# Filler transposes on the tensor engine to keep it busy through the start-up sequence of a fused decoder layer

A Trainium2 kernel in raw Bass, reviewed for correctness before it was run.

## The reference

~~~python
import numpy as np
import jax
import jax.numpy as jnp
def _softmax(x, axis=-1):
    return jax.nn.softmax(x, axis=axis)
def _gelu(x):
    return jax.nn.gelu(x, approximate=True)
def _silu(x):
    return jax.nn.silu(x)
def _sigmoid(x):
    return jax.nn.sigmoid(x)
def _layernorm(x, axis=-1, eps=1e-05):
    m = jnp.mean(x, axis=axis, keepdims=True)
    v = jnp.var(x, axis=axis, keepdims=True)
    return (x - m) / jnp.sqrt(v + eps)
def _scatter_add(tgt, idx, src, axis=0):
    return tgt.at[idx].add(src)
def _segment_sum(src, seg, n):
    return jax.ops.segment_sum(src, seg, n)
kernel_name = 'mk_decoder_postln_d1_seqx_r4_d3e54d'
def setup_inputs(seed: int=0):
    np.random.seed(seed)
    _w = jnp.asarray
    def _rec_inputs():
        import jax
        import jax.numpy as jnp
        _rk = jax.random.key(seed)
        x = 0.0001212 + 1 * jax.random.normal(jax.random.fold_in(_rk, 1), (8, 256, 512), jnp.float32)
        _lenS = 256 - jax.random.randint(jax.random.fold_in(_rk, 7), (8,), 0, max(1, 256 // 4) + 1, jnp.int32)
        _lenS2 = 256 - jax.random.randint(jax.random.fold_in(_rk, 8), (8,), 0, max(1, 256 // 4) + 1, jnp.int32)
        _ctx_2048P = jax.random.normal(jax.random.fold_in(_rk, 11), (8, 16, 512), jnp.float32)
        _ctx_2048c = jax.random.dirichlet(jax.random.fold_in(_rk, 511), 0.3 * jnp.ones((16,), jnp.float32), (8, 256))
        _ctx_2048t = jnp.einsum('bsk,bkd->bsd', _ctx_2048c, _ctx_2048P)
        _ctx_2048t = _ctx_2048t * jax.lax.rsqrt(jnp.mean(jnp.square(_ctx_2048t)) + 1e-12) * 0.953939
        ctx_2048 = 0.000173663 + 1.0001 * (_ctx_2048t + 0.3 * jax.random.normal(jax.random.fold_in(_rk, 611), (8, 256, 512), jnp.float32))
        return (x, ctx_2048)
    x, ctx_2048 = _rec_inputs()
    def _L0_attn_setup():
        import jax, jax.numpy as jnp
        import numpy as np
        EPS = 1e-05
        def _linear_scan(a, b):
            def combine(c1, c2):
                a1, b1 = c1
                a2, b2 = c2
                return (a2 * a1, a2 * b1 + b2)
            _, h = jax.lax.associative_scan(combine, (a, b), axis=1)
            return h
        key = jax.random.key(seed)
        ks = jax.random.split(key, 6)
        B, S, D = (4, 1024, 512)
        scale = 1.0 / np.sqrt(D)
        x = jax.random.normal(ks[0], (B, S, D), dtype=jnp.float32)
        Wi = jax.random.normal(ks[1], (D, D), dtype=jnp.float32) * scale
        Wf = jax.random.normal(ks[2], (D, D), dtype=jnp.float32) * scale
        Wg = jax.random.normal(ks[3], (D, D), dtype=jnp.float32) * scale
        w_norm = jnp.ones((D,), dtype=jnp.float32)
        Wo = jax.random.normal(ks[4], (D, D), dtype=jnp.float32) * scale
        return {'x': x, 'Wi': Wi, 'Wf': Wf, 'Wg': Wg, 'w_norm': w_norm, 'Wo': Wo}
    _L0_attn_all = _L0_attn_setup()
    _L0_attn_in = {k: v for k, v in _L0_attn_all.items() if k in ('Wi', 'Wf', 'Wg', 'w_norm', 'Wo')}
    del _L0_attn_all
    def _L0_xattn_setup():
        import jax, jax.numpy as jnp
        import numpy as np
        B_DIM, T_DIM, C_DIM = (16, 256, 512)
        def _wkv(w, u, k, v):
            Bn, Tn, Cn = k.shape
            NEG_INF = jnp.float32(-1e+38)
            def step(carry, kv_t):
                p, q, o = carry
                kt, vt = kv_t
                no = jnp.maximum(o, u + kt)
                A = jnp.exp(o - no)
                E = jnp.exp(u + kt - no)
                y = (A * p + E * vt) / (A * q + E)
                no2 = jnp.maximum(w + o, kt)
                A2 = jnp.exp(w + o - no2)
                E2 = jnp.exp(kt - no2)
                return ((A2 * p + E2 * vt, A2 * q + E2, no2), y)
            init = (jnp.zeros((Bn, Cn), k.dtype), jnp.zeros((Bn, Cn), k.dtype), jnp.full((Bn, Cn), NEG_INF, k.dtype))
            kT = jnp.moveaxis(k, 1, 0)
            vT = jnp.moveaxis(v, 1, 0)
            _, yT = jax.lax.scan(step, init, (kT, vT))
            return jnp.moveaxis(yT, 0, 1)
        key = jax.random.key(seed)
        k1, k2, k3, k4 = jax.random.split(key, 4)
        w = -jnp.exp(jax.random.normal(k1, (C_DIM,), jnp.float32))
        u = jax.random.normal(k2, (C_DIM,), jnp.float32)
        k = jax.random.normal(k3, (B_DIM, T_DIM, C_DIM), jnp.float32)
        v = jax.random.normal(k4, (B_DIM, T_DIM, C_DIM), jnp.float32)
        return {'B': B_DIM, 'T': T_DIM, 'C': C_DIM, 'w': w, 'u': u, 'k': k, 'v': v}
    _L0_xattn_all = _L0_xattn_setup()
    _L0_xattn_in = {k: v for k, v in _L0_xattn_all.items() if k in ('w', 'u')}
    del _L0_xattn_all
    def _L0_ffn_setup():
        import jax, jax.numpy as jnp
        import numpy as np
        QMAX = 127.0
        EPS = 1e-08
        def _quant_dequant(v, axis):
            scale = jnp.max(jnp.abs(v), axis=axis, keepdims=True) / QMAX
            scale = jnp.maximum(scale, EPS)
            q = jnp.clip(jnp.round(v / scale), -QMAX, QMAX)
            return q * scale
        def _ste(v, axis):
            return v + jax.lax.stop_gradient(_quant_dequant(v, axis) - v)
        key = jax.random.key(seed)
        k1, k2, k3 = jax.random.split(key, 3)
        H, I = (512, 1408)
        x = jax.random.normal(k1, (4, 512, H), dtype=jnp.float32)
        w_gate_up = jax.random.normal(k2, (2 * I, H), dtype=jnp.float32) * H ** (-0.5)
        w_down = jax.random.normal(k3, (H, I), dtype=jnp.float32) * I ** (-0.5)
        return {'x': x, 'w_gate_up': w_gate_up, 'w_down': w_down}
    _L0_ffn_all = _L0_ffn_setup()
    _L0_ffn_in = {k: v for k, v in _L0_ffn_all.items() if k in ('w_gate_up', 'w_down')}
    del _L0_ffn_all
    return {'x': x, 'ctx_2048': ctx_2048, 'L0_attn_Wi': _L0_attn_in['Wi'], 'L0_attn_Wf': _L0_attn_in['Wf'], 'L0_attn_Wg': _L0_attn_in['Wg'], 'L0_attn_w_norm': _L0_attn_in['w_norm'], 'L0_attn_Wo': _L0_attn_in['Wo'], 'L0_xattn_w': _L0_xattn_in['w'], 'L0_xattn_u': _L0_xattn_in['u'], 'L0_ffn_w_gate_up': _L0_ffn_in['w_gate_up'], 'L0_ffn_w_down': _L0_ffn_in['w_down']}
def reference(x, ctx_2048, L0_attn_Wi, L0_attn_Wf, L0_attn_Wg, L0_attn_w_norm, L0_attn_Wo, L0_xattn_w, L0_xattn_u, L0_ffn_w_gate_up, L0_ffn_w_down):
    import jax
    import jax.numpy as jnp
    def _L0_attn_ref(x, Wi, Wf, Wg, w_norm, Wo):
        import jax, jax.numpy as jnp
        import numpy as np
        EPS = 1e-05
        def _linear_scan(a, b):
            def combine(c1, c2):
                a1, b1 = c1
                a2, b2 = c2
                return (a2 * a1, a2 * b1 + b2)
            _, h = jax.lax.associative_scan(combine, (a, b), axis=1)
            return h
        i = jnp.einsum('bsd,ed->bse', x, Wi)
        f = jnp.einsum('bsd,ed->bse', x, Wf)
        g = jnp.einsum('bsd,ed->bse', x, Wg)
        logf = jax.nn.log_sigmoid(f)
        a = jnp.exp(logf)
        b = jax.nn.silu(i) * (1.0 - a)
        h = _linear_scan(a, b)
        xg = h * (g * jax.nn.sigmoid(g))
        var = jnp.mean(jnp.square(xg), axis=-1, keepdims=True)
        y = xg * jax.lax.rsqrt(var + EPS) * w_norm
        return jnp.einsum('bse,de->bsd', y, Wo)
    def _L0_xattn_ref(B, T, C, w, u, k, v):
        import jax, jax.numpy as jnp
        import numpy as np
        B_DIM, T_DIM, C_DIM = (16, 256, 512)
        def _wkv(w, u, k, v):
            Bn, Tn, Cn = k.shape
            NEG_INF = jnp.float32(-1e+38)
            def step(carry, kv_t):
                p, q, o = carry
                kt, vt = kv_t
                no = jnp.maximum(o, u + kt)
                A = jnp.exp(o - no)
                E = jnp.exp(u + kt - no)
                y = (A * p + E * vt) / (A * q + E)
                no2 = jnp.maximum(w + o, kt)
                A2 = jnp.exp(w + o - no2)
                E2 = jnp.exp(kt - no2)
                return ((A2 * p + E2 * vt, A2 * q + E2, no2), y)
            init = (jnp.zeros((Bn, Cn), k.dtype), jnp.zeros((Bn, Cn), k.dtype), jnp.full((Bn, Cn), NEG_INF, k.dtype))
            kT = jnp.moveaxis(k, 1, 0)
            vT = jnp.moveaxis(v, 1, 0)
            _, yT = jax.lax.scan(step, init, (kT, vT))
            return jnp.moveaxis(yT, 0, 1)
        return _wkv(w, u, k, v)
    def _L0_ffn_ref(x, w_gate_up, w_down):
        import jax, jax.numpy as jnp
        import numpy as np
        QMAX = 127.0
        EPS = 1e-08
        def _quant_dequant(v, axis):
            scale = jnp.max(jnp.abs(v), axis=axis, keepdims=True) / QMAX
            scale = jnp.maximum(scale, EPS)
            q = jnp.clip(jnp.round(v / scale), -QMAX, QMAX)
            return q * scale
        def _ste(v, axis):
            return v + jax.lax.stop_gradient(_quant_dequant(v, axis) - v)
        I = w_down.shape[1]
        xq = _ste(x, axis=-1)
        w1q = _ste(w_gate_up, axis=-1)
        gate_up = jnp.einsum('bsh,oh->bso', xq, w1q)
        gate, up = (gate_up[..., :I], gate_up[..., I:])
        h = jax.nn.silu(gate) * up
        hq = _ste(h, axis=-1)
        w2q = _ste(w_down, axis=-1)
        return jnp.einsum('bsi,oi->bso', hq, w2q)
    x = _layernorm(x + _L0_attn_ref(x, L0_attn_Wi, L0_attn_Wf, L0_attn_Wg, L0_attn_w_norm, L0_attn_Wo), axis=-1)
    x = _layernorm(x + _L0_xattn_ref(8, 256, 512, L0_xattn_w, L0_xattn_u, x, ctx_2048), axis=-1)
    x = _layernorm(x + _L0_ffn_ref(x, L0_ffn_w_gate_up, L0_ffn_w_down), axis=-1)
    return x
_drawn_inputs = setup_inputs
def setup_inputs(seed=0):
    import zlib
    import numpy as np
    out = dict(_drawn_inputs(seed))
    spreads = {'L0_attn_w_norm': (1.0, 0.2)}
    factors = {}
    for name, (base, spread) in spreads.items():
        noise = np.random.default_rng([zlib.crc32(name.encode()), seed]).standard_normal(out[name].shape)
        drawn = base * np.exp(spread * noise) if base else spread * noise
        out[name] = jnp.asarray(drawn.astype(out[name].dtype))
    for name, factor in factors.items():
        out[name] = (out[name] * factor).astype(out[name].dtype)
    return out
~~~

## The kernel before

This version passed the check below.

Parts that the change does not touch are left out, as marked.

~~~python
import concourse.bass as bass
from concourse import mybir
from contextlib import ExitStack
F32 = mybir.dt.float32
F32R = mybir.dt.float32r
F16 = mybir.dt.float16
BF16 = mybir.dt.bfloat16
ALU = mybir.AluOpType
ACT = mybir.ActivationFunctionType
AX = mybir.AxisListType
P = 128
BATCHES, T, D, I = 8, 256, 512, 1408
DB = D // P
TB = T // P
IB = I // P
TILES = BATCHES * TB
EPS = 1e-5
QMAX = 127.0
QEPS = 1e-8
HALF = 1536.0
ROUND = float(3 * 2 ** 22 + 0x6600)
CHUNKS = [(0, 512), (512, 512), (1024, I - 1024)]
NC = len(CHUNKS)
PARTS = [(0, (IB + 1) // 2), ((IB + 1) // 2, IB // 2)]
UP_LOADS = 2 * IB // 2
LOADS = UP_LOADS + DB
RING = 3
ROWS = 2 * IB + DB
SPREADS = [(0, IB, 6), (IB, 2 * IB, UP_LOADS), (2 * IB, ROWS, LOADS)]
PROJ = 6
U_CAP, U_FREE = 72.0, 16.0
def decoder_layer(nc, xT, x, cT, wfT, wiT, wgT, w_norm, woT, w, u, w_gate_up, w_down, out,
                  scratch):
    ctx = ExitStack()
    with ctx:
        def sb(name, shape, dt=F32):
            return ctx.enter_context(nc.sbuf_tensor(name, shape, dt))
        def sem(name):
            return ctx.enter_context(nc.semaphore(name))
# ... lines 40 to 45 left out
        identity = sb("identity", [P, P])
        identity16 = sb("identity16", [P, P], F16)
        ones = sb("ones", [P, DB])
        minus_ones = sb("minus_ones", [P, DB])
# ... lines 50 to 122 left out
        proj_ps = ctx.enter_context(nc.psum_tensor("proj_ps", [P, 2, 512], F32))
        turn_ps = ctx.enter_context(nc.psum_tensor("turn_ps", [P, 1024], F32))
        slot_ps = ctx.enter_context(nc.psum_tensor("slot_ps", [P, 2, 1024], F32))
        turn_feat = turn_ps[:, :].rearrange("p (c t) -> p c t", c=DB)
        turn_tok = turn_ps[:, :].rearrange("p (b d) -> p b d", b=TB)
        turn_16 = turn_ps[:, 0:512].bitcast(F16).rearrange("p (c t) -> p c t", c=DB)
        sumsq_ps = turn_ps[:, 512:512 + TB]
        def slot_16(s, n):
            return slot_ps[:, s, 0:n // 2].bitcast(F16)
        def part_16(s, part):
            n = PARTS[part][1] * P
            return slot_ps[:, s, part * 512:part * 512 + n // 2].bitcast(F16)
        def blocks(t, h):
            return t[:, h * (DB // 2):(h + 1) * (DB // 2), :]
        def flat_half(t, h):
            return blocks(t, h).rearrange("p c t -> p (c t)")
        def low_halves(ap):
            return ap.bitcast(F16)[:, 0::2]
        def flat(t):
            return t[:, :, :].rearrange("p c t -> p (c t)")
# ... lines 143 to 151 left out
        OUT_PROJ = 3
# ... lines 153 to 188 left out
        forget_ready = sem("forget_ready")
        inp_ready = sem("inp_ready")
        forget_cut = sem("forget_cut")
        h_ready = sem("h_ready")
        xg_ready = sem("xg_ready")
        xg_high_ready = sem("xg_high_ready")
        xg_low_ready = sem("xg_low_ready")
# ... lines 196 to 217 left out
        den_ready = sem("den_ready")
        num_ready = sem("num_ready")
        first_ready = sem("first_ready")
        ln_ready = sem("ln_ready")
# ... lines 222 to 265 left out
        def _(sp):
            def load_xT(b):
                wait(sp, h_ready, b)
                sp.dma_start(forget[:, :, :], xT[b]).then_inc(xT_loaded, 16)
            def load_x(b):
# ... lines 271 to 312 left out
            def iteration(b):
                load_xT(b + 2)
                load_c(b + 1)
                store(b * TB - 2, b - 1, 0)
                load_x(b + 2)
                store(b * TB - 1, b - 1, 1)
            load_rows(0)
            load_half((0, 0))
            load_xT(0)
            load_columns()
            load_half((0, 1))
            load_half((1, 0))
            load_rows(1)
            load_half((1, 1))
            load_rows(2)
            load_half((2, 0))
            load_half((2, 1))
            load_rows(3)
            load_x(0)
            load_rows(4)
            load_half((OUT_PROJ, 0))
            load_rows(5)
            load_half((OUT_PROJ, 1))
            load_xT(1)
            for q in range(6, 8):
                load_rows(q)
            store_scales(0)
            load_rows(8)
            load_c(0)
            for q in range(9, 13):
                load_rows(q)
            spread_scales(0)
            load_x(1)
            store_scales(1)
            load_xT(2)
            for q in range(13, 15):
                load_rows(q)
            store_scales(2)
            spread_scales(1)
            spread_scales(2)
            load_c(1)
            load_x(2)
            with sp.Fori(1, BATCHES - 2) as b:
                iteration(b)
            load_c(7)
            store(10, 5, 0)
            store(11, 5, 1)
            store(12, 6, 0)
            store(13, 6, 1)
            store(14, 7, 0)
            store(15, 7, 1)
            for par in range(2):
                sp.wait_ge(out_stored[par], 16 * BATCHES)
        @block.tensor
        def _(pe):
            def product(out, pairs):
                terms = [(a, b) for a, _, b, _ in pairs]
                terms += [(al, b) for _, al, b, _ in pairs]
                terms += [(a, bl) for a, _, _, bl in pairs]
                for i, (a, b) in enumerate(terms):
                    last = nc.tensor.matmul(out, a, b, start=(i == 0), stop=(i == len(terms) - 1))
                return last
            def project(b, k):
                m, half = k // 2, k % 2
                if k == 0:
                    pe.wait_ge(x_high_ready, b + 1)
                    pe.wait_ge(x_low_ready, b + 1)
                if isinstance(b, int) and b == 0:
                    pe.wait_ge(half_high, 2 * m + 2)
                    if m == 0:
                        pe.wait_ge(f_low, 2)
                    else:
                        pe.wait_ge(ig_low, 2 * m)
                if k < 2:
                    wait(pe, z1_ready, b * TB - TB + k + 1)
                else:
                    pe.wait_ge(proj_read, b * PROJ + k - 1)
                for j in range(2):
                    e = slice((half * 2 + j) * P, (half * 2 + j + 1) * P)
                    last = product(proj_ps[:, k % 2, j * T:(j + 1) * T],
                                   [(proj_high[:, m, d, e], proj_low[:, m, d, e],
                                     x_high[:, d, :], x_low[:, d, :]) for d in range(DB)])
                last.then_inc(proj_done, 1)
            def sum_squares(b):
                pe.wait_ge(sq_sum_ready, b + 1)
                if isinstance(b, int) and b == 0:
                    pe.wait_ge(consts_ready, 1)
                wait(pe, z2_ready, 2 * b)
                for t in range(TB):
                    last = nc.tensor.matmul(sumsq_ps[:, t:t + 1], sq[:, 0, t * P:(t + 1) * P],
                                            ones[:, 0:1], start=True, stop=True)
                last.then_inc(sumsq_done, 1)
            def project_out(b, t):
                if isinstance(b, int) and b == 0:
                    pe.wait_ge(half_high, 2 * OUT_PROJ + 2)
                    pe.wait_ge(wo_low_ready, 2)
                pe.wait_ge(xg_high_ready, b + 1)
                pe.wait_ge(xg_low_ready, b + 1)
                pe.wait_ge(proj_read, b * PROJ + 5 + t)
                tok = slice(t * P, (t + 1) * P)
                product(proj_ps[:, t, :],
                        [(xg_high[:, e, tok], xg_low[:, e, tok], wo_high[:, e, :],
                          wo_low[:, e, :]) for e in range(DB)]).then_inc(wo_done, 1)
            def turn_keys(b, h):
                pe.wait_ge(x1_ready, b * TB + TB)
                pe.wait_ge(msq_ready, b + 1)
                wait(pe, xq_ready, b)
                for t in range(TB):
                    for c in range(2 * h, 2 * h + 2):
                        last = nc.tensor.transpose(turn_feat[:, c, t * P:(t + 1) * P],
                                                   x1[:, t, c * P:(c + 1) * P], identity[:, :])
                last.then_inc(k_turned, 1)
            def turn_values(b, h):
                pe.wait_ge(y_ready, 2 * b + 2)
                pe.wait_ge(first_ready, b + 1)
                pe.wait_ge(msq_ready, b + 1)
                for t in range(TB):
                    for c in range(2 * h, 2 * h + 2):
                        last = nc.tensor.transpose(turn_tok[:, t, c * P:(c + 1) * P],
                                                   num[:, c, t * P:(t + 1) * P], identity[:, :])
                last.then_inc(y_turned, 1)
            def turn_inputs(b):
                pe.wait_ge(x2_rounded, 2 * b + 2)
                pe.wait_ge(z2_ready, 2 * b + 2)
                for c in range(DB):
                    for t in range(TB):
                        last = nc.tensor.transpose(turn_16[:, c, t * P:(t + 1) * P],
                                                   low_halves(z2[:, t, c * P:(c + 1) * P]),
                                                   identity16[:, :])
                last.then_inc(xq_turned, 1)
            def mlp_up(b, par, t, chunks=range(NC)):
                n = b * TB + t
                for c in chunks:
                    at, width = CHUNKS[c]
                    s = (t + c) % 2
                    if isinstance(n, int) and n == 1 and c < 2:
                        pe.wait_ge(mlp_read, c + 2)
                    if c == 0:
                        if t == 0:
                            pe.wait_ge(xq_ready, b + 1)
                        if isinstance(n, int) and n == 0:
                            pe.wait_ge(rows_kept, LOADS)
                        wait(pe, hq_ready, 2 * n - 2)
                    elif c == 1:
                        wait(pe, down_read, n - 1)
                    else:
                        pe.wait_ge(mlp_read, n * NC + 1)
                    for half in range(2):
                        for d in range(DB):
                            last = nc.tensor.matmul(
                                slot_ps[:, s, half * 512:half * 512 + width],
                                xqT[:, par, d, t * P:(t + 1) * P],
                                w1q[:, d, half * I + at:half * I + at + width],
                                start=(d == 0), stop=(d == DB - 1))
                    last.then_inc(mlp_done, 1)
            def chunks_read(n):
                return (min(n + 2, TILES) if isinstance(n, int) else n + 2) * NC
            def turn_hidden(n, t, part):
                s = (t + 1 + NC) % 2
                if isinstance(n, int) and n == TILES - 1:
                    pe.wait_ge(down_read, n)
                pe.wait_ge(hid_rounded, 2 * n + part + 1)
                pe.wait_ge(mlp_read, chunks_read(n) - 1)
                first, count = PARTS[part]
                for i in range(count):
                    last = nc.tensor.transpose(part_16(s, part)[:, i * P:(i + 1) * P],
                                               low_halves(hid_buf(t)[:, (first + i) * P:
                                                                     (first + i + 1) * P]),
                                               identity16[:, :])
                last.then_inc(hq_turned, 1)
            def mlp_down(n, t):
                s = (t + NC) % 2
                pe.wait_ge(mlp_read, chunks_read(n))
                for part, (first, count) in enumerate(PARTS):
                    pe.wait_ge(hq_ready, 2 * n + part + 1)
                    for i in range(first, first + count):
                        last = nc.tensor.matmul(slot_ps[:, s, 0:D], hqT[:, i, :], w2q[:, i, :],
                                                start=(i == 0), stop=(i == IB - 1))
                last.then_inc(down_done, 1)
            def turn_rows(q):
                pe.wait_ge(rows_rounded, q + 1)
                wait(pe, rows_kept, q - 1)
                r = ring[:, q % RING, :]
                if q < UP_LOADS:
                    o = slot_16(q % 2, 2 * D).rearrange("p (d a o) -> p d a o", d=DB, a=2)
                    for a in range(2):
                        for d in range(DB):
                            last = nc.tensor.transpose(
                                o[:, d, a, :], low_halves(r[:, a * D + d * P:a * D + (d + 1) * P]),
                                identity16[:, :])
                else:
                    for i in range(IB):
                        last = nc.tensor.transpose(slot_16(q % 2, I)[:, i * P:(i + 1) * P],
                                                   low_halves(r[:, i * P:(i + 1) * P]),
                                                   identity16[:, :])
                last.then_inc(rows_turned, 1)
            def warm_up():
                for _ in range(24):
                    nc.tensor.transpose(proj_ps[:, 0, 0:P // 2].bitcast(F16), identity16[:, :],
                                        identity16[:, :])
            def iteration(b, par):
                n = b * TB
                mlp_up(b, par, 0, [0])
                mlp_up(b, par, 0, [1])
                turn_keys(b + 1, 0)
                turn_keys(b + 1, 1)
                mlp_up(b, par, 0, [2])
                project(b + 2, 0)
                project(b + 2, 1)
                project(b + 2, 2)
                turn_hidden(n - 1, 1, 0)
                turn_hidden(n - 1, 1, 1)
                project(b + 2, 3)
                mlp_down(n - 1, 1)
                mlp_up(b, par, 1, [0])
                project(b + 2, 4)
                project(b + 2, 5)
                mlp_up(b, par, 1, [1])
                mlp_up(b, par, 1, [2])
                turn_values(b + 1, 0)
                turn_values(b + 1, 1)
                turn_hidden(n, 0, 0)
                turn_hidden(n, 0, 1)
                project_out(b + 2, 0)
                sum_squares(b + 2)
                project_out(b + 2, 1)
                mlp_down(n, 0)
                turn_inputs(b + 1)
            pe.wait_ge(identity_ready, 1)
            warm_up()
            turn_rows(0)
            warm_up()
            project(0, 0)
            project(0, 1)
            turn_rows(1)
            project(0, 2)
            turn_rows(2)
            project(0, 3)
            project(0, 4)
            project(0, 5)
            for q in range(3, 6):
                turn_rows(q)
            project_out(0, 0)
            sum_squares(0)
            project_out(0, 1)
            turn_rows(6)
            project(1, 0)
            for q in range(7, 9):
                turn_rows(q)
            turn_keys(0, 0)
            turn_keys(0, 1)
            project(1, 1)
            turn_rows(9)
            project(1, 2)
            project(1, 3)
            project(1, 4)
            project(1, 5)
            turn_values(0, 0)
            for q in range(10, 12):
                turn_rows(q)
            turn_values(0, 1)
            project_out(1, 0)
            sum_squares(1)
            turn_rows(12)
            project_out(1, 1)
            project(2, 0)
            for q in range(13, 15):
                turn_rows(q)
            project(2, 1)
            turn_inputs(0)
            project(2, 2)
            turn_keys(1, 0)
            mlp_up(0, 0, 0, [0])
            turn_keys(1, 1)
            mlp_up(0, 0, 0, [1])
            project(2, 3)
            mlp_up(0, 0, 0, [2])
            project(2, 4)
            project(2, 5)
            turn_values(1, 0)
            turn_values(1, 1)
            mlp_up(0, 0, 1, [0])
            mlp_up(0, 0, 1, [1])
            project_out(2, 0)
            project_out(2, 1)
            mlp_up(0, 0, 1, [2])
            sum_squares(2)
            turn_hidden(0, 0, 0)
            turn_hidden(0, 0, 1)
            turn_inputs(1)
            mlp_down(0, 0)
            iteration(1, 1)
            with pe.Fori(2, BATCHES - 2, 2) as b:
                iteration(b, 0)
                iteration(b + 1, 1)
            mlp_up(6, 0, 0, [0])
            turn_keys(7, 0)
            turn_keys(7, 1)
            mlp_up(6, 0, 0, [1])
            mlp_up(6, 0, 0, [2])
            turn_hidden(11, 1, 0)
            turn_hidden(11, 1, 1)
            mlp_down(11, 1)
            mlp_up(6, 0, 1, [0])
            turn_values(7, 0)
            turn_values(7, 1)
            mlp_up(6, 0, 1, [1])
            mlp_up(6, 0, 1, [2])
            turn_hidden(12, 0, 0)
            turn_hidden(12, 0, 1)
            mlp_down(12, 0)
            turn_inputs(7)
            mlp_up(7, 1, 0, [0])
            mlp_up(7, 1, 0, [1])
            mlp_up(7, 1, 0, [2])
            turn_hidden(13, 1, 0)
            turn_hidden(13, 1, 1)
            mlp_down(13, 1)
            mlp_up(7, 1, 1, [0])
            mlp_up(7, 1, 1, [1])
            mlp_up(7, 1, 1, [2])
            turn_hidden(14, 0, 0)
            turn_hidden(14, 0, 1)
            mlp_down(14, 0)
            turn_hidden(15, 1, 0)
            turn_hidden(15, 1, 1)
            mlp_down(15, 1)
        @block.scalar
        def _(act):
            def read_projection(b, k):
                m = k // 2
                e = slice(k % 2 * 2, k % 2 * 2 + 2)
                act.wait_ge(proj_done, b * PROJ + k + 1)
                if m == 1:
                    wait(act, x1_ready, b * TB)
                if m == 2:
                    wait(act, sumsq_done, b)
                src = proj_ps[:, k % 2, :].rearrange("p (e t) -> p e t", e=2)
                dst = (forget, inp, gate)[m]
                if m == 0:
                    nc.scalar.activation(dst[:, e, :], src, ACT.Tanh, bias=zero_bias[:, :],
                                         scale=0.5).then_inc(proj_read, 1)
                else:
                    nc.scalar.activation(dst[:, e, :], src, ACT.Silu,
                                         bias=zero_bias[:, :]).then_inc(proj_read, 1)
            def forget_gate(b):
                act.wait_ge(proj_read, b * PROJ + 2)
                nc.scalar.activation(forget[:, :, :], forget[:, :, :], ACT.Identity,
                                     bias=gate_bias[:, :], scale=0.5).then_inc(forget_ready, 1)
            def split_x(b):
                act.wait_ge(xT_loaded, b * 16 + 16)
                wait(act, proj_done, b * PROJ)
                nc.scalar.activation(x_high[:, :, :], forget[:, :, :], ACT.Identity,
                                     bias=zero_bias[:, :]).then_inc(x_high_ready, 1)
            def split_states(b):
                act.wait_ge(xg_ready, b + 1)
                wait(act, wo_done, b * TB)
                nc.scalar.activation(xg_high[:, :, :], inp[:, :, :], ACT.Identity,
                                     bias=zero_bias[:, :]).then_inc(xg_high_ready, 1)
            def split_half(k):
                m, half = k
                act.wait_ge(half_loaded[k], 16)
                if m == OUT_PROJ:
                    act.wait_ge(cols_loaded, 48)
                    for j in range(2):
                        e = 2 * half + j
                        last = nc.scalar.activation(wo_high[:, e, :], staging[k][:, j, :],
                                                    ACT.Identity, bias=zero_bias[:, :],
                                                    scale=w_norm_col[:, e:e + 1])
                else:
                    last = nc.scalar.activation(proj_high[:, m, 2 * half:2 * half + 2, :],
                                                staging[k], ACT.Identity, bias=zero_bias[:, :])
                last.then_inc(half_high, 1)
            def square(b):
                act.wait_ge(xg_ready, b + 1)
                nc.scalar.activation(sq[:, :, :], inp[:, :, :], ACT.Square,
                                     bias=zero_bias[:, :]).then_inc(sq_ready, 1)
            def exponential(b, h):
                act.wait_ge(k_turned, 2 * b + h + 1)
                wait(act, xq_turned, b)
                if isinstance(b, int) and b == 0:
                    act.wait_ge(biases_ready, 2)
                    act.wait_ge(ig_low, 4)
                for c in range(2 * h, 2 * h + 2):
                    last = nc.scalar.activation(num[:, c, :], turn_feat[:, c, :], ACT.Exp,
                                                bias=key_bias[:, c:c + 1])
                last.then_inc(e_copy_ready, 1)
                for c in range(2 * h, 2 * h + 2):
                    last = nc.scalar.activation(turn_feat[:, c, :], turn_feat[:, c, :], ACT.Exp,
                                                bias=key_bias[:, c:c + 1])
                last.then_inc(e_ready, 1)
            def logarithm(b, h):
                act.wait_ge(den_ready, 2 * b + h + 1)
                nc.scalar.activation(blocks(turn_feat, h), blocks(den, h), ACT.Ln,
                                     bias=zero_bias[:, :]).then_inc(ln_ready, 1)
            def reciprocal(b, h):
                act.wait_ge(ln_ready, 2 * b + h + 1)
                nc.scalar.activation(blocks(rec_copy, h), blocks(turn_feat, h), ACT.Exp,
                                     bias=zero_bias[:, :], scale=-1.0).then_inc(rec_copy_ready, 1)
                nc.scalar.activation(blocks(turn_feat, h), blocks(turn_feat, h), ACT.Exp,
                                     bias=zero_bias[:, :], scale=-1.0).then_inc(rec_ready, 1)
            def normalise_1(b):
                act.wait_ge(shift1_ready, b + 1)
                wait(act, k_turned, 2 * b)
                wait(act, z2_ready, 2 * b)
                if isinstance(b, int) and b == 0:
                    act.wait_ge(ig_low, 4)
                for t in range(TB):
                    nc.scalar.activation(x1[:, t, :], z1[:, t, :], ACT.Identity,
                                         bias=shift1[:, t:t + 1],
                                         scale=rstd1[:, t:t + 1]).then_inc(x1_ready, 1)
            def normalise_3(n, t):
                act.wait_ge(shift3_ready, n + 1)
                nc.scalar.activation(y3[:, t, :], z3[:, t, :], ACT.Identity,
                                     bias=shift3[:, t:t + 1],
                                     scale=rstd3[:, t:t + 1]).then_inc(y3_ready, 1)
            def round_2(b, par, t):
                act.wait_ge(x2_inv_ready, b + 1)
                nc.scalar.activation(z2[:, t, :], x2[:, par, t, :], ACT.Identity,
                                     bias=round_bias[:, :],
                                     scale=x2_inv[:, t:t + 1]).then_inc(x2_rounded, 1)
            def read_inputs(b, par):
                act.wait_ge(xq_turned, b + 1)
                wait(act, mlp_done, (b - 1) * TB * NC)
                nc.scalar.activation(xqT[:, par, :, :], turn_16, ACT.Identity,
                                     bias=half_bias[:, :]).then_inc(xq_ready, 1)
            def silu(b, par, t, chunks=range(NC)):
                n = b * TB + t
                for c in chunks:
                    at, width = CHUNKS[c]
                    act.wait_ge(gate_scaled, n * NC + c + 1)
                    g = gate_buf[:, at:at + width]
                    nc.scalar.activation(g, g, ACT.Silu, bias=zero_bias[:, :],
                                         scale=x2_scale[:, par, t:t + 1]).then_inc(silu_ready, 1)
            def round_hidden(n, t, part):
                act.wait_ge(hid_inv_ready, n + 1)
                first, count = PARTS[part]
                h = hid_buf(t)[:, first * P:(first + count) * P]
                nc.scalar.activation(h, h, ACT.Identity, bias=round_bias[:, :],
                                     scale=hid_inv[:, t:t + 1]).then_inc(hid_rounded, 1)
            def read_hidden(n, t, part):
                act.wait_ge(hq_turned, 2 * n + part + 1)
                wait(act, down_done, n)
                first, count = PARTS[part]
                nc.scalar.activation(
                    hqT[:, first:first + count, :].rearrange("p i t -> p (i t)"),
                    part_16((t + 1 + NC) % 2, part), ACT.Identity,
                    bias=half_bias[:, :]).then_inc(hq_ready, 1)
            def keep_rows(q):
                act.wait_ge(rows_turned, q + 1)
                if q < UP_LOADS:
                    dst, n = w1q[:, :, 2 * q * P:(2 * q + 2) * P], 2 * D
                    src = slot_16(q % 2, n).rearrange("p (d o) -> p d o", d=DB)
                else:
                    o = (q - UP_LOADS) * P
                    dst = w2q[:, :, o:o + P]
                    src = slot_16(q % 2, I).rearrange("p (i o) -> p i o", i=IB)
                nc.scalar.activation(dst, src, ACT.Identity,
                                     bias=half_bias[:, :]).then_inc(rows_kept, 1)
            def decay():
                act.wait_ge(cols_loaded, 48)
                act.wait_ge(biases_ready, 2)
                nc.scalar.activation(decay_col[:, :], w_col[:, :], ACT.Exp,
                                     bias=zero_bias[:, :])
                nc.scalar.activation(bonus_col[:, :], u_cap[:, :], ACT.Exp,
                                     bias=zero_bias[:, :]).then_inc(decay_col_ready, 1)
            def exp_tables():
                nc.scalar.preload_act_table_set("natural_log_exp_and_others")
            def silu_tables():
                nc.scalar.preload_act_table_set("silu_and_others")
            def iteration(b, par):
                n = b * TB
                split_x(b + 2)
                silu(b, par, 0, [0])
                exp_tables()
                exponential(b + 1, 0)
                exponential(b + 1, 1)
                silu_tables()
                read_projection(b + 2, 0)
                silu(b, par, 0, [1])
# ... lines 793 to 975 left out
        def _(pool):
# ... lines 977 to 1108 left out
            nc.gpsimd.wait_ge(identity_zeroed, 2)
            nc.gpsimd.tensor_copy(identity16[:, :], identity[:, :]).then_inc(identity_ready, 1)
            pool.wait_ge(consts_ready, 1)
            round_rows(0)
# ... lines 1113 to 1185 left out
        def _(dve):
# ... lines 1187 to 1202 left out
            def weigh_inputs(b):
                dve.wait_ge(forget_ready, b + 1)
                dve.wait_ge(proj_read, b * PROJ + 4)
                nc.vector.scalar_tensor_tensor(flat(inp), flat(forget), 1.0, flat(inp),
                                               ALU.subtract, ALU.mult).then_inc(inp_ready, 1)
            def recurrence(b):
                dve.wait_ge(inp_ready, b + 1)
                nc.vector.memset(forget[:, :, 0:1], 0.0).then_inc(forget_cut, 1)
                dve.wait_ge(forget_cut, b + 1)
                nc.vector.tensor_tensor_scan(flat(inp), flat(forget), flat(inp), 0.0, ALU.mult,
                                             ALU.subtract).then_inc(h_ready, 1)
            def gating(b):
                dve.wait_ge(h_ready, b + 1)
                dve.wait_ge(proj_read, b * PROJ + 6)
                nc.vector.tensor_tensor(flat(inp), flat(inp), flat(gate),
                                        ALU.mult).then_inc(xg_ready, 1)
            def split_states(b):
                dve.wait_ge(xg_high_ready, b + 1)
# ... lines 1221 to 1269 left out
            def numerator(b, h):
                dve.wait_ge(p_ready, 2 * b + h + 1)
                for c in range(2 * h, 2 * h + 2):
                    last = nc.vector.scalar_tensor_tensor(
                        num[:, c, 1:], num[:, c, 1:], bonus_col[:, c:c + 1],
                        p_state[:, c, 1:T], ALU.mult, ALU.add)
                last.then_inc(num_ready, 1)
            def divide(b, h):
                dve.wait_ge(rec_ready, 2 * b + h + 1)
                dve.wait_ge(num_ready, 2 * b + h + 1)
                nc.vector.tensor_tensor(blocks(turn_feat, h)[:, :, 1:], blocks(num, h)[:, :, 1:],
                                        blocks(turn_feat, h)[:, :, 1:],
# ... lines 1282 to 1321 left out
            def scale_products(b, t, chunks=range(NC)):
                n = b * TB + t
                for c in chunks:
# ... lines 1325 to 1332 left out
                    s = (t + c) % 2
                    nc.vector.tensor_tensor(gate_buf[:, at:at + width], slot_ps[:, s, 0:width],
                                            scale_rows[:, at:at + width],
                                            ALU.mult).then_inc(gate_scaled, 1)
                    nc.vector.tensor_tensor(hid_buf(t)[:, at:at + width],
                                            slot_ps[:, s, 512:512 + width],
                                            scale_rows[:, I + at:I + at + width],
                                            ALU.mult).then_inc(mlp_read, 1)
# ... lines 1341 to 1371 left out
            def read_down(n, b, t):
# ... lines 1373 to 1376 left out
                s = (t + NC) % 2
                nc.vector.scalar_tensor_tensor(z3[:, t, :], slot_ps[:, s, 0:D],
                                               hid_scale[:, t:t + 1], scale_rows[:, 2 * I:],
                                               ALU.mult, ALU.mult).then_inc(down_read, 1)
# ... lines 1381 to 1624 left out
def kernel(**inputs):
# ... lines 1626 to 1656 left out
    args = [nc.dram_tensor(f"{name}_dram", a.shape, mybir.dt.from_np(a.dtype),
                           kind="ExternalInput").ap() for name, a in arrays.items()]
    out = nc.dram_tensor("out_dram", (BATCHES, TB, P, D), F32, kind="ExternalOutput").ap()
    scratch = nc.dram_tensor("scratch_dram", (1, ROWS * P), F32, kind="Internal").ap()
# ... lines 1661 to 1664 left out
~~~

## The change

The tensor engine sits idle at several points of the start-up sequence while it waits for the vector and scalar engines, and an idle array drops to its slow clock. The change adds `keep_busy(count)`, which issues dummy fp16 transposes of the identity into 64 columns of `slot_ps`. Calls go into the idle stretches before `project_out(0, 0)`, `project(1, 0)`, `turn_rows(9)`, `turn_values(0, 0)` and `turn_values(1, 0)`. Extra waits on `xg_ready`, `inp_ready`, `h_ready` and `num_ready` spread the filler over the stretches before `project_out(0, 0)`, `turn_values(0, 0)` and `turn_values(1, 0)`; the results of the dummy transposes are never read.

~~~diff
--- before.py
+++ after.py
@@ -509,8 +509,12 @@
             def warm_up():
                 for _ in range(24):
                     nc.tensor.transpose(proj_ps[:, 0, 0:P // 2].bitcast(F16), identity16[:, :],
                                         identity16[:, :])
+            def keep_busy(count):
+                for _ in range(count):
+                    nc.tensor.transpose(slot_ps[:, 0, 960:1024].bitcast(F16), identity16[:, :],
+                                        identity16[:, :])
             def iteration(b, par):
                 n = b * TB
                 mlp_up(b, par, 0, [0])
                 mlp_up(b, par, 0, [1])
@@ -551,23 +555,33 @@
             project(0, 4)
             project(0, 5)
             for q in range(3, 6):
                 turn_rows(q)
+            keep_busy(28)
+            pe.wait_ge(xg_ready, 1)
+            keep_busy(28)
             project_out(0, 0)
             sum_squares(0)
             project_out(0, 1)
             turn_rows(6)
+            keep_busy(40)
             project(1, 0)
-            for q in range(7, 9):
-                turn_rows(q)
+            turn_rows(7)
+            turn_rows(8)
             turn_keys(0, 0)
             turn_keys(0, 1)
             project(1, 1)
+            keep_busy(24)
             turn_rows(9)
             project(1, 2)
             project(1, 3)
             project(1, 4)
             project(1, 5)
+            keep_busy(28)
+            pe.wait_ge(inp_ready, 2)
+            keep_busy(40)
+            pe.wait_ge(h_ready, 2)
+            keep_busy(36)
             turn_values(0, 0)
             for q in range(10, 12):
                 turn_rows(q)
             turn_values(0, 1)
@@ -588,8 +602,13 @@
             project(2, 3)
             mlp_up(0, 0, 0, [2])
             project(2, 4)
             project(2, 5)
+            keep_busy(28)
+            pe.wait_ge(num_ready, 4)
+            keep_busy(36)
+            pe.wait_ge(h_ready, 3)
+            keep_busy(28)
             turn_values(1, 0)
             turn_values(1, 1)
             mlp_up(0, 0, 1, [0])
             mlp_up(0, 0, 1, [1])
~~~

## The check

The check is the build for the chip, then a run in the instruction-level simulator with its race detector on. The run must end, and the outputs must be finite and agree with the reference within bounds. The ways it can end:

A. it passes
B. a data race: two accesses to the same memory (SBUF, PSUM or DRAM) that nothing orders, a PSUM bank conflict among them
C. a semaphore race: a wait that different increments can meet, or an increment or clear that is not ordered with a wait and can change what the wait sees
D. deadlock or hang: instructions wait on each other for ever, whether the build finds the cycle, the simulator stops, or the run times out
E. NaN or inf turns up in an output or on the way
F. wrong values: finite, but they differ from the reference by more than the check allows
G. a read of memory that was never written or still holds another tile's data, or an access out of bounds
H. the build refuses the kernel: no space, an operand or instruction that the hardware rules do not allow, or a check of the builder such as low-precision accumulation
I. the chip stops the program with an error

## The review, before the run

**Where the filler lands.** `slot_ps` is [128, 2, 1024] fp32, so each slot covers two 2 KiB banks. `slot_ps[:, 0, 960:1024]` is the tail of slot 0's second bank, columns 512 to 1023. The transposes cover all 128 partitions, so every quadrant of that bank is written. The Trainium skill's PSUM page says engines must be kept apart by bank and quadrant, and that disjoint columns still collide.

**Early groups (all calls before `turn_values(0, 0)`).** Rows with q < 11 use `slot_16(q % 2, 2 * D)`, which is fp32 columns 0:512, the first bank only. `keep_rows` reads the same columns. The first use of slot 0's second bank by real work is `turn_rows(12)`, where 1408 fp16 values fill columns 0:704. It is issued after these calls. Safe.

**Last group (after `project(2, 5)`).** `mlp_up(0, 0, 0, [2])` has t=0, c=2, so s=0 and width=384. It writes columns 0:384 and 512:896 of slot 0. The vector engine then reads `slot_ps[:, s, 512:512 + width]` in `scale_products`, in the bank the filler writes. That read increments `mlp_read` to 3.

The tensor engine must have seen `mlp_read >= 3` before touching this bank again, unless another chain implies it:
- `mlp_up` with c=2 waited only for `mlp_read >= n * NC + 1`, which is 1. This closes chunk 0, whose up half did occupy columns 960:1024, but not chunk 2.
- `project(2, 4)` and `project(2, 5)` wait for `proj_read` 15 and 16, increments by the scalar engine. At best an earlier `silu` there waited for `gate_scaled` 3. That precedes the up-half read.
- `keep_busy(28)` itself has no wait.
- `pe.wait_ge(num_ready, 4)` could cover the read only if chunk 2 precedes `numerator(1, 1)` in vector order. It comes after the first 28 transposes in any case.

The existing code protects this reuse: `mlp_up(0, 0, 1, [1])` writes slot 0 only after `pe.wait_ge(mlp_read, c + 2)`, which is 3. The filler is issued ahead of that wait. Bytes are disjoint (896 < 960), so values survive; the exposure is a bank conflict between a tensor write and a vector read. The hidden vector and scalar prologues might supply an order, but no visible line does.

**Written bits.** A 2-byte transpose clears the bank's bits. No accumulation group is open at any call, and each later matmul group begins with `start=(d == 0)`. Safe.

**Row reads in the last group.** `keep_rows(12)` and `keep_rows(14)` read slot 0 up to column 704. `mlp_up` for n=0 waits for `rows_kept` 15. Safe.

**New waits.** `xg_ready` 1 is already required through `xg_high_ready`. `num_ready` 4 is needed by `divide(1, 1)`, which appears to feed `y_ready` 4. `inp_ready` 2 and `h_ready` 2 need projections 1,0 to 1,3, and `h_ready` 3 needs 2,0 to 2,3, all issued earlier. A cycle would form if the vector engine placed recurrence 1 or 2 behind work depending on the following `turn_values`. That order is hidden, so a small risk remains. The visible increments of these semaphores come from the vector engine alone, and waits of the at-least kind add no ambiguity.

**Operands.** 64 fp32 columns bitcast to fp16 give 128 columns, the same form as `warm_up`. `identity16` is covered by `identity_ready`. The build should accept it, and no uninitialised data is consumed.

**Least trust:** the first `keep_busy(28)` after `project(2, 5)`, against the vector read of chunk 2.

A 0.34, B 0.53, C 0.02, D 0.07, E 0.005, F 0.01, G 0.01, H 0.01, I 0.005

Forecast: B.

## The result

The version failed with a data race.

~~~text
PsumBankConflict: PSUM bank conflict (core 0): PE WRITE(slot_ps) and the earlier DVE READ(slot_ps) both use PSUM bank 5, partitions 0-31, and nothing orders them: the earlier instruction is DVE instruction #128 and engine PE is only synchronized with DVE instructions through #116. Two engines may not access one 2048-byte PSUM bank within the same 32-partition quadrant at the same time, reads included and whether or not their bytes overlap (here partitions 0-127 on DVE and 0-127 on PE): the bank is one single-ported RAM per partition and the hardware does not arbitrate. On trn2 the NEFF runs to completion and NRT reports TRAINIUM_NC_ERROR_TYPE_PSUM_COLLISION (NRT_EXEC_COMPLETED_WITH_ERR, code 1004), a colliding read can return corrupted data and a colliding Activation or DVE write is mostly dropped; measured for every pairing of a PE write, an Activation read or write and a DVE read or write in one block, clean across quadrants and across banks. Order the two with a semaphore wait, or put them on different banks. (neuron-cc's scheduler fences such pairs, in a pass concourse does not run; Tile serializes the accesses to each PSUM bank.)
Prior Instruction I-4495 : DVE TensorTensor out=[dt.float32@ring_set+1024:[[4224, 128], [1, 384]]] in=[dt.float32@slot_ps_set+512:[[2048, 128], [1, 384]], dt.float32@scale_rows_set+2432:[[3328, 128], [1, 384]]] op=AluOpType.mult  update:S[mlp_read]++1
Current Instruction I-1239 :  PE Matmult out=[dt.float16@slot_ps_set+1920:[[4096, 128], [1, 128]]] in=[dt.float16@identity16_set:[[128, 128], [1, 128]], dt.float16@identity16_set:[[128, 128], [1, 128]]] start_tensor_calc=True stop_tensor_calc=True is_transpose=True tile_size=(128, 128) tile_position=(0, 0) 
~~~

## The repair

A later version passed the same check. Against the failing version:

~~~diff
--- before.py
+++ after.py
@@ -504,22 +504,21 @@
                     for i in range(IB):
                         last = nc.tensor.transpose(slot_16(q % 2, I)[:, i * P:(i + 1) * P],
                                                    low_halves(r[:, i * P:(i + 1) * P]),
                                                    identity16[:, :])
                 last.then_inc(rows_turned, 1)
             def warm_up():
                 for _ in range(24):
                     nc.tensor.transpose(proj_ps[:, 0, 0:P // 2].bitcast(F16), identity16[:, :],
                                         identity16[:, :])
-            def keep_busy(count):
+            def keep_busy(count, spare=slot_ps[:, 0, 512:512 + P // 2]):
                 for _ in range(count):
-                    nc.tensor.transpose(slot_ps[:, 0, 960:1024].bitcast(F16), identity16[:, :],
-                                        identity16[:, :])
+                    nc.tensor.transpose(spare.bitcast(F16), identity16[:, :], identity16[:, :])
             def iteration(b, par):
                 n = b * TB
                 mlp_up(b, par, 0, [0])
                 mlp_up(b, par, 0, [1])
                 turn_keys(b + 1, 0)
                 turn_keys(b + 1, 1)
                 mlp_up(b, par, 0, [2])
                 project(b + 2, 0)
                 project(b + 2, 1)
@@ -597,23 +596,24 @@
             project(2, 2)
             turn_keys(1, 0)
             mlp_up(0, 0, 0, [0])
             turn_keys(1, 1)
             mlp_up(0, 0, 0, [1])
             project(2, 3)
             mlp_up(0, 0, 0, [2])
             project(2, 4)
             project(2, 5)
-            keep_busy(28)
+            pe.wait_ge(proj_read, 2 * PROJ + 5)
+            keep_busy(28, proj_ps[:, 0, 0:P // 2])
             pe.wait_ge(num_ready, 4)
-            keep_busy(36)
+            keep_busy(36, proj_ps[:, 0, 0:P // 2])
             pe.wait_ge(h_ready, 3)
-            keep_busy(28)
+            keep_busy(28, proj_ps[:, 0, 0:P // 2])
             turn_values(1, 0)
             turn_values(1, 1)
             mlp_up(0, 0, 1, [0])
             mlp_up(0, 0, 1, [1])
             project_out(2, 0)
             project_out(2, 1)
             mlp_up(0, 0, 1, [2])
             sum_squares(2)
             turn_hidden(0, 0, 0)
~~~

## Which parts matter

Each of these was run through the same check:

- only the part of the repair at lines 513 to 516 (from `def keep_busy(count):`) of the failing version: failed with a data race, as before

## Why

`keep_busy` writes `slot_ps[:, 0, 960:1024].bitcast(F16)`. These are the last 64 fp32 columns of slot 0, in that slot's second 2 KiB bank (columns 512 to 1023). If the PSUM tensors are laid out as declared, `proj_ps` takes banks 0 and 1, `turn_ps` 2 and 3, and slot 0 takes 4 and 5. The message's bank 5 fits that.

The write in the message is one of these fillers. Its output starts at fp16 offset 1920, which is 2 × 960, and both inputs are `identity16`.

The read is the up half of chunk 2 in `scale_products`. It takes 384 columns from `slot_ps` offset 512, and `scale_rows` from 2432, which is I + 1024. It increments `mlp_read`. Slot 0 with c = 2 needs t = 0, since `s = (t + c) % 2`. The only such product issued before the last filler group is that of `mlp_up(0, 0, 0, [2])`, so the read brings `mlp_read` to 3.

On the tensor engine the order is `mlp_up(0, 0, 0, [2])`, `project(2, 4)`, `project(2, 5)`, then the last filler group.
- The c = 2 trip waited only for `mlp_read` 1.
- The two projections wait on `proj_read`, which the scalar engine increments.
- The proper guard for this bank, `pe.wait_ge(mlp_read, c + 2)` with value 3, comes later, in `mlp_up(0, 0, 1, [1])`.

So the filler can be issued while the vector engine still reads the bank. The tool found the tensor engine synchronised with the vector engine only through instruction #116, and the read is #128. The columns are disjoint (512 to 895 against 960 to 1023), but the rule is by bank and quadrant, so that does not help.

The repair sends the three calls of the last group to `proj_ps[:, 0, 0:P // 2]` and puts `pe.wait_ge(proj_read, 2 * PROJ + 5)` in front. They then no longer touch the bank that the vector engine reads. The wait is for 17, the increment given when the scalar engine has read `project(2, 4)` out of `proj_ps[:, 0, :]`. Without it the filler could meet that scalar read, because `project(2, 5)` has waited only for 16 (not run). The next real writer of that bank, `project_out(2, 0)`, waits for the same 17, so this wait only moves earlier. This cures the conflict: the writes leave the bank, and their new place is ordered by a semaphore.

The new default, columns 512 to 575, has nothing to do with the cure. It is the same bank, and now even the same columns as the read. That part alone still failed with a data race. The `spare` parameter is needed only so that the last three calls can pass another place. The earlier filler groups stayed in bank 5 in the version that passed.

A wait for `mlp_read` 3 before the last group would also supply the order, provided the vector engine reaches that read without needing the later `turn_values`. That was not run.

The evidence does not settle which of the three last calls the message names, nor which wait brought the tensor engine to #116. It also does not show whether the new wait or the new place would have sufficed alone.

## On a chip

Yes, if the filler and the read overlap in time. The PSUM page of the Trainium skill reports that a tensor-engine write and a vector-engine read in one bank and quadrant, disjoint columns included, raise `PSUM_COLLISION`: the run ends with status 1004 and the read mostly gets wrong data. The tool message gives the same status and says that a colliding read can return corrupted data; whether the timing meets on a given run is not shown.

## The review in hindsight

The review named the fault and chose its letter. The deciding step was to place the filler by bank rather than by column, then to ask which wait covers the chunk 2 read: `mlp_up` with c=2 "waited only for `mlp_read >= n * NC + 1`, which is 1", while the guard with value 3 comes after the filler. The message confirms the pair of instructions. It also confirms that no hidden prologue line supplied the order, which the review had left open.

One sentence is wrong: "Bytes are disjoint (896 < 960), so values survive". The PSUM page says that colliding reads return wrong data even at disjoint columns of a bank. Disjoint bytes therefore do not protect this read on the chip, and the conflict could corrupt the up half of chunk 2.

Its finding that the earlier filler groups are safe agrees with the repair, which leaves them in the same bank and passes.

## What to carry to other kernels

When dummy matmuls or transposes are added to keep the tensor engine busy, treat their output as a real PSUM write to the whole bank and to every quadrant it covers. Unused columns are no protection while another engine reads or writes elsewhere in that bank and quadrant. For each call, find the last read or write of the bank by each other engine and the wait for it that the tensor engine has already passed at that point in its order; a guard that stands later in the code does not count. Check also that no other engine's next access to the bank can start before the filler has finished, that no data still to be read lies in the columns it writes, and that no accumulation group is open there, since a 2-byte transpose clears the bank's written bits.
